# A change to a kernel

A Trainium2 kernel in raw Bass. Each change is traced through the code before it is run; then its result is given, and at the end why.

## The inputs

From the reference program:

~~~python
kernel_name = 'mk_xattn_ffn_d1_seqx_r4_2a1544'
~~~

The reference program's inputs, by name, type and shape:

~~~text
x: float32 [16, 100, 512]
ctx_2048: float32 [16, 361, 512]
L0_xattn_Wq: float32 [512, 512]
L0_xattn_bq: float32 [512]
L0_xattn_Wkv: float32 [512, 1024]
L0_xattn_bkv: float32 [1024]
L0_xattn_Wp: float32 [512, 512]
L0_xattn_bp: float32 [512]
L0_ffn_w13: float32 [2816, 512]
L0_ffn_w2: float32 [512, 1408]
L0_ffn_norm_w: float32 [1408]
~~~

## The kernel

This version passes the check below. Parts that the changes do not touch are left out, as marked.

~~~python
from contextlib import ExitStack
import numpy as np
import concourse.bass as bass
from concourse import mybir
F32, BF16, F16 = mybir.dt.float32, mybir.dt.bfloat16, mybir.dt.float16
I8, U8, U16, F32R = mybir.dt.int8, mybir.dt.uint8, mybir.dt.uint16, mybir.dt.float32r
ALU = mybir.AluOpType
ACT = mybir.ActivationFunctionType
X = mybir.AxisListType.X
P = 128
TOK, C, KEYS, H, HD = 1600, 512, 5776, 16, 32
FF = 1408
NK = C // P
NF = FF // P
NT = -(-TOK // P)
LAST = TOK - (NT - 1) * P
FULL = NT - 1
NU = -(-KEYS // P)
ULAST = KEYS - (NU - 1) * P
KP = NU * P
GH = 4
NG = H // GH
GC = GH * HD
PAIRT = 2 * FULL + 1
NA = H // 2 * PAIRT
PHASE = GH // 2 * PAIRT
PARTS = 3
WPARTS = 2
PV_PART = (0, 12, 24, 36, NU)
NPV = len(PV_PART) - 1
VT_LO = (0, 16, 32)
K_CAST, K_SPLIT, K_STORE = 1, 2, 3
LAG = 4
VRING = 4
PAD_SCORE = 1.0e30
CHUNK = 1536
CW = [min(CHUNK, KEYS - c) for c in range(0, KEYS, CHUNK)]
NC_ = len(CW)
ODD_HEAD_AT, EVEN_HEAD_AT = [1, 3, 5, 6, 8], [15, 16, 18, 20, 22]
OUT_AT = 7
NB = 4
BATCH = [list(range(b, min(b + NB, NU))) for b in range(0, NU, NB)]
NBT = len(BATCH)
WSP = 4
WP_AT = (NG - 1) * PHASE - 4
EARLY_W = {0: (NG - 1) * PHASE + 8, 1: NA - PAIRT + 2, 2: NA - PAIRT + 10}
DEEP = 4
FRONT = 4
DONE_CH = (NG - 1) * GC
ROWS_AT = [(NG - 1) * PHASE + 10 + 3 * t for t in range(NT)]
GSPLIT = 640
WPIECES = 8
BIAS_AT = 2
W2_SPLIT = [(0, 4), (4, 8), (8, NF)]
RING = 4
MAGIC = 12582912.0
Q_AFTER = {b: [b] if b < 9 else [] for b in range(NBT)}
Q_AFTER[NBT - 1] = list(range(9, NT))
Q_HEAD = 9
LN255 = float(np.log(255.0))
EPS = 1e-5
F16_UNIT = float(2.0 ** 24)
QSCALE = float(1.0 / np.sqrt(np.float32(HD)))
def plan_units():
    steps, start = {}, 0
    for g in range(1, NG):
        for u in range(NU):
            steps[g, u] = start + u - (u // 16 if g > 1 else u // 6)
        start = steps[g, NU - 1] + 7
    return steps
STEP_OF_UNIT = plan_units()
UNITS = {}
for _unit, _step in STEP_OF_UNIT.items():
    UNITS.setdefault(_step, []).append(_unit)
def tile_of(i):
    p, j = divmod(i, PAIRT)
    if j == 2 * FULL:
        return p, [(2 * p, FULL * P, LAST, 0), (2 * p + 1, FULL * P, LAST, LAST)]
    return p, [(2 * p + j // FULL, (j % FULL) * P, P, 0)]
class Chain:
    def __init__(self, eng, sem):
        self.eng, self.sem, self.n = eng, sem, 0
    def mark(self, ins):
        self.n += 1
        ins.then_inc(self.sem, 1)
    def sync(self):
        self.eng.wait_ge(self.sem, self.n)
    def link(self, ins):
        self.mark(ins)
        self.sync()
def build(nc, x, ctxt, ctxl, Wq, bq, Wkv, bkv, Wp, bp, w13T, w2T, norm_w, eye, Qd, Kd, Od, Rd, Bd, out):
    ctx = ExitStack()
    with ctx:
        def sb(name, shape, dt):
            return ctx.enter_context(nc.sbuf_tensor(name, shape, dt))
        def sem(name):
            return ctx.enter_context(nc.semaphore(name))
        ident = sb("ident", [P, P], F32)
        ones = sb("ones", [P, P], BF16)
        BK3 = sb("BK3", [P, C], BF16)
        BV = sb("BV", [P, NG], F32)
        SV = sb("SV", [P, NG], F32)
        VMX = sb("VMX", [P, 2, NBT], F32)
        VS3 = sb("VS3", [P, 2, 3], F32)
        SQN = sb("SQN", [P, NT, H], F32)
        SQP = sb("SQP", [P, H // 2], F32)
        ZB = sb("ZB", [P, NA], F32)
        RZ = sb("RZ", [P, NA], F32)
        MN = sb("MN", [P, 2, NC_], F32)
        MS = sb("MS", [P, 2, 1], F32)
        MJ = sb("MJ", [P, NC_], F32)
        st = sb("st", [P, 2, 8], F32)
        mv = sb("mv", [P, 2, 2], F32)
        sd = sb("sd", [P, 2, 2], F32)
        am = sb("am", [P, 3, H], F32)
        kam = sb("kam", [P, 2, 2, NB * GH], F32)
        sc = sb("sc", [P, DEEP, 16], F32)
        stage = ExitStack()
        def tmp(name, shape, dt, scope=stage):
            return scope.enter_context(nc.sbuf_tensor(name, [P] + shape, dt))[:]
        def ring(name, n, shape, dt, scope=stage):
            return [tmp(f"{name}{r}", shape, dt, scope) for r in range(n)]
        CT = ring("CT", RING, [NK, P], F32)
        KB = ring("KB", 2, [NB, GH, HD + 1], F32)
        VV = ring("VV", 2, [NB * P], F32)
        KI = tmp("KI", [NB, GC], I8)
        KD = tmp("KD", [NB, GC], F32)
        KE = tmp("KE", [NB, GC], F32)
        KS = tmp("KS", [NB, GH, P], BF16)
        VV += [tmp(f"VV{b}", [NB * P], F32) for b in range(2, 5)]
        VB = ring("VB", VRING, [NB * P], BF16)
        WG = tmp("WG", [NK, 2, GC], F32)
        VI = [tmp("VI0", [NU, GC], BF16)]
        KT, QT = [None, None], [None, None]
        for r in (1, 0):
            KT[r], QT[r] = tmp(f"KT{r}", [KEYS], BF16), tmp(f"QT{r}", [NT * P], BF16)
        with ExitStack() as early:
            BK = tmp("BK", [C], F32, early)
            BR = tmp("BR", [C], F32, early)
            BH = tmp("BH", [C], BF16, early)
            BM = tmp("BM", [C], BF16, early)
            BL = tmp("BL", [C], BF16, early)
            BQ = tmp("BQ", [C], F32, early)
            BP = tmp("BP", [C], F32, early)
            BPP = ring("BPP", PARTS, [C], BF16, early)
        S = ring("S", 2, [KP], F32)
        Pr = ring("Pr", 2, [NU // 2, P, 2], U8)
        PP = ring("PP", 2, [NU // 2, P], U16)
        with ExitStack() as early:
            VF = tmp("VF", [KP], F32, early)
        PT = ring("PT", 2, [NU, P], U16)
        VI.append(tmp("VI1", [NU, GC], BF16))
        with ExitStack() as early:
            WQ = tmp("WQ", [NK, C], F32, early)
            XT = ring("XT", 2, [C], F32, early)
            XN = ring("XN", 2, [C], F32, early)
            XNT = ring("XNT", 2, [NK, P], F32, early)
            QF = tmp("QF", [H, HD], F32, early)
            QS = ring("QS", 2, [H, P], BF16, early)
        KT.append(tmp("KT2", [KEYS], BF16))
        QT.append(tmp("QT2", [NT * P], BF16))
        with ExitStack() as early:
            VV += [tmp(f"VV{b}", [len(BATCH[b]) * P - (P - ULAST) * (b == NBT - 1)], F32, early) for b in range(5, NBT)]
        with ExitStack() as early:
            OL = ring("OL", 2, [DONE_CH], F32, early)
            XR = ring("XR", 2, [C], F32, early)
            XO = ring("XO", 2, [C], F32, early)
            OT = tmp("OT", [NK - 1, P], F32, early)
        XIF = [tmp("XIF0", [NK, P], F32R)]
        XI = [tmp("XI0", [C], BF16)]
        XB = ring("XB", 2, [C], F32)
        Y = tmp("Y", [C], F32)
        X1 = [tmp("X10", [C], F32)]
        XIT = tmp("XIT", [NK, P], BF16)
        OT3 = tmp("OT3", [P], F32)
        tmp("PADA", [16], F32)
        AO = tmp("AO", [NT, 2, 2 * HD], F32)
        stage.close()
        stage = ExitStack()
        ctx.enter_context(stage)
        WP = tmp("WP", [NK, C], F32, stage)
        with ExitStack() as unsplit:
            W13F = tmp("W13F", [NK, WPARTS, 2 * FF], F32, unsplit)
            W2F = tmp("W2F", [NF, WPARTS, C], F32, unsplit)[:, :, 1, :]
        W13 = tmp("W13", [NK, WPARTS, 2 * FF], F32R, stage)
        W2 = tmp("W2", [NF, WPARTS, C], F32R, stage)
        IQF = ring("IQF", 2, [NF, P], F32R, stage)
        WN = tmp("WN", [FF], F32, stage)
        G = tmp("G", [FF], F32, stage)
        GW = tmp("GW", [FF], F32, stage)
        IQ = tmp("IQ", [FF], BF16, stage)
        IQT = tmp("IQT", [NF, P], BF16, stage)
        YO = ring("YO", 2, [C], F32, stage)
        tmp("PAD", [1456], F32, stage)
        X1 += [tmp(f"X1{r}", [C], F32, stage) for r in range(1, DEEP)]
        XI.append(tmp("XI1", [C], BF16, stage))
        TG = tmp("TG", [FF], F32, stage)
        XIF.append(tmp("XIF1", [NK, P], F32R, stage))
        def halves(k):
            low = 0 if k == 2 else 1
            return W13[:, k, 1 - low, :], W13[:, k, low, :], W13F[:, k, low, :]
        PS = [ctx.enter_context(nc.psum_tensor(f"PS{i}", [P, CHUNK], F32)) for i in range(2)]
        PO = ctx.enter_context(nc.psum_tensor("PO", [P, C], F32))
        PK = ctx.enter_context(nc.psum_tensor("PK", [P, C], F32))
        names = """cst s_x0 s_x1 s_w s_sd s_xn s_tp s_tpe s_q s_qe s_qs s_qd0 s_qd1 s_wg s_wg1 s_bk s_b3 s_bv s_ku s_kve
                   s_kr s_kn s_ki s_kc s_k6 s_k8 s_kh s_kd s_kl s_kp s_vr s_v8 s_vt s_vg s_vi s_wp s_q0 s_ao s_qk s_ev s_mx s_exp s_pad s_pvp s_pv s_pve s_rz
                   s_nrm s_nr0 s_un s_ao0 s_ao1 s_dve s_act s_pool
                   r_ol0 r_ol1 r_x0 r_x1 r_b r_bp r_bd r_b3 r_tp r_ot r_pr r_xo r_st0 r_st1
                   f_tp f_tpe f_pr f_x1 f_xb0 f_xb1 f_sd1 f_sd1d f_xi f_xit
                   f_up0 f_up f_rl f_g f_ss f_sd2 f_sd2d f_gw f_iq f_iqt f_dn f_yo f_out0 f_out1 f_w0 f_w1 f_hi f_lo f_c f_wn f_fsc f_xif f_iqf""".split()
        M = {n: sem(n) for n in names}
# ... lines 212 to 220 left out
        def unit_rows(u):
            return ULAST if u == NU - 1 else P
        def unit_bank(g, u):
            if g == 0 or STEP_OF_UNIT[g, u] < 0:
                return (PO if u % 2 else PK)[:, 0:2 * GC]
            half = g * NU + u - first_of_step(g, u)
            return PK[:, half * 2 * GC:(half + 1) * 2 * GC]
        def rows(t):
            return LAST if t == FULL else P
        def first_of_step(g, u):
            a, b = UNITS[STEP_OF_UNIT[g, u]][0]
            return a * NU + b
        def last_of_step(g, u):
            a, b = UNITS[STEP_OF_UNIT[g, u]][-1]
            return a * NU + b
        dve_batches = {}
        for g in range(1, NG):
            for b, us in enumerate(BATCH):
                dve_batches.setdefault(STEP_OF_UNIT[g, us[-1]] + 2, []).append((g, b))
        v_step_of = {STEP_OF_UNIT[g, NU - 1] + 4: g for g in range(1, NG)}
        v_turns = {}
        for g in range(1, NG):
            for b in range(NBT):
                v_turns.setdefault(STEP_OF_UNIT[g, NU - 1] + 5 + b * 2 // 3, []).append((g, b))
        @block.sync
        def _(sp):
            def load_unit(g, u):
                k = g * NU + u
                n = unit_rows(u)
                if k >= RING:
                    sp.wait_ge(M["s_ku"], k - RING + 1)
                sp.dma_start(CT[k % RING][:, :, 0:n], ctxl if u == NU - 1 else ctxt[u]).then_inc(s_ct[k % RING], 16)
            def store_k(g, b):
                kb, us = g * NBT + b, BATCH[b]
                full = len(us) - (us[-1] == NU - 1)
                sp.wait_ge(M["s_kp"], kb + 1)
                sp.wait_ge(M["s_kh"], kb + 1)
                sp.dma_start(Kd[g, us[0] * P:(us[0] + full) * P].rearrange("(n p) h c -> p n (h c)", p=P),
                             KS[:, 0:full].rearrange("p n h c -> p n (h c)")).then_inc(M["s_kd"], 16)
                if full < len(us):
                    sp.dma_start(Kd[g, KEYS - ULAST:KEYS], KS[0:ULAST, full]).then_inc(M["s_kl"], 16)
            def load_wg(g):
                if g:
                    sp.wait_ge(M["s_ku"], g * NU)
                sp.dma_start(WG[:, :, 0, :], wkv_v[:, :, g * GC:(g + 1) * GC]).then_inc(M["s_wg"], 16)
                sp.dma_start(WG[:, :, 1, :], wkv_v[:, :, C + g * GC:C + (g + 1) * GC]).then_inc(M["s_wg1"], 16)
            def turn_v(g, b):
                kb, us = g * NBT + b, BATCH[b]
                sp.wait_ge(M["s_vg"], kb - NBT + 1)
                if b == 0 and g >= 2:
                    sp.wait_ge(M["s_pv"], PHASE * (g - 1))
                sp.dma_start_transpose(VI[g % 2][:, us[0]:us[-1] + 1, :],
                                       VB[kb % VRING][:, 0:len(us) * P]).then_inc(s_vb[kb % VRING], 16)
            def load_x(t):
                s = M[f"s_x{t % 2}"]
                if t >= 2:
                    sp.wait_ge(M["s_xn"], t - 1)
                if t < FULL:
                    sp.dma_start(XT[t % 2], x_v[t * P:(t + 1) * P, :]).then_inc(s, 16)
                else:
                    for part in range(2):
                        sp.dma_start(XT[t % 2][part * LAST:(part + 1) * LAST, :],
                                     x_v[t * P:TOK, :]).then_inc(s, 16)
# ... lines 284 to 299 left out
            def store_q(t):
                sp.wait_ge(M["s_qs"], t + 1)
                sp.dma_start(Qd[t * P:(t + 1) * P], QS[t % 2]).then_inc(M[f"s_qd{t % 2}"], 16)
# ... lines 303 to 312 left out
            for g in range(NG):
                sp.dma_start(BV[:, g:g + 1], bkv[C + g * GC:C + (g + 1) * GC].rearrange("(p a) -> p a", a=1)).then_inc(M["s_bv"], 16)
            load_x(2)
            sp.dma_start(BP, bp.partition_broadcast(P)).then_inc(M["r_b"], 16)
# ... lines 317 to 341 left out
            for s in range(3):
                for g, u in UNITS[s]:
                    load_unit(g, u)
            store_k(0, NBT - 2)
# ... lines 346 to 352 left out
            def store_out(p):
                sp.wait_ge(M["s_nrm"], p + 1)
                sp.dma_start(Od[:, 2 * HD * p:2 * HD * (p + 1)].rearrange("(t p) c -> p t c", p=P),
                             AO[:, :, p % 2, :]).then_inc(M[f"s_ao{p % 2}"], 16)
            def load_rows(t):
                if t == 0:
                    sp.wait_ge(M["s_ao0"], 16 * (H // 4 - 1))
                    sp.wait_ge(M["s_ao1"], 16 * (H // 4 - 1))
                if t >= 2:
                    sp.wait_ge(M["r_tp"], t - 1)
                sp.dma_start(OL[t % 2], Od[t * P:(t + 1) * P, 0:DONE_CH]).then_inc(M[f"r_ol{t % 2}"], 16)
            def load_x_rows(t):
                if t >= 2:
                    sp.wait_ge(M["r_pr"], t - 1)
                sp.dma_start(XR[t % 2][0:rows(t), :], x_v[t * P:t * P + rows(t), :]).then_inc(M[f"r_x{t % 2}"], 16)
            def store_rows(t):
                sp.wait_ge(M["r_xo"], t + 1)
                sp.dma_start(Rd[t * P:t * P + rows(t), :], XO[t % 2][0:rows(t), :]).then_inc(M[f"r_st{t % 2}"], 16)
            def load_base(t):
                sp.wait_ge(M[f"r_st{t % 2}"], 16 * (t // 2 + 1))
                sp.wait_ge(*((M["f_x1"], t - 1) if t >= 2 else (M["r_pr"], NT - 1 + (t == 0))))
                sp.dma_start(XB[t % 2][0:rows(t), :], Rd[t * P:t * P + rows(t), :]).then_inc(M[f"f_xb{t % 2}"], 16)
            def load_w13(k, e):
                cols = slice(e * 2 * FF // WSP, (e + 1) * 2 * FF // WSP)
                sp.dma_start(halves(k)[2][:, cols], w13T[k * P:(k + 1) * P, cols]).then_inc(M[f"f_w{k % 2}"], 16)
            def turn_tokens(t):
                n = rows(t)
                if t + 2 < NT:
                    load_base(t + 2)
                sp.wait_ge(M["f_xi"], t + 1)
                if t:
                    sp.wait_ge(M["f_xif"], t)
                sp.dma_start_transpose(XIT[:, :, 0:n], XI[t % 2][0:n, :]).then_inc(M["f_xit"], 16)
# ... lines 386 to 393 left out
            for i in range(NA):
                p, j = divmod(i, PAIRT)
                for g, u in UNITS.get(i + 3, []):
                    if u == 0:
                        load_wg(g)
                    load_unit(g, u)
                for g, b in dve_batches.get(i - K_STORE, []):
                    store_k(g, b)
                if j == OUT_AT and 0 < p < H // 2 - 1:
                    store_out(p - 1)
                if i + 3 in ROWS_AT:
                    load_rows(ROWS_AT.index(i + 3))
                if i + 1 in ROWS_AT:
                    load_x_rows(ROWS_AT.index(i + 1))
                if i - 2 in ROWS_AT:
                    store_rows(ROWS_AT.index(i - 2))
                if i == WP_AT:
                    sp.wait_ge(M["r_bd"], 16 * PARTS)
                    sp.wait_ge(M["s_kve"], NG * NU)
                    sp.dma_start(BK3[0:PARTS, :], Bd).then_inc(M["r_b3"], 16)
                if 0 <= i - WP_AT < NK:
# ... lines 415 to 419 left out
                if j in ODD_HEAD_AT:
                    load_head(2 * p + 1, ODD_HEAD_AT.index(j))
                if j in EVEN_HEAD_AT and p + 1 < H // 2:
                    load_head(2 * p + 2, EVEN_HEAD_AT.index(j))
                if i == NA - 2:
# ... lines 425 to 437 left out
            def load_w2(n):
                lo, hi = W2_SPLIT[n]
                sp.dma_start(W2F[:, lo:hi], w2T[lo * P:hi * P].rearrange("(k p) c -> p k c", p=P)).then_inc(s_w2[n], 16)
# ... lines 441 to 465 left out
            sp.wait_ge(M["f_out1"], 16 * (NT // 2))
        @block.tensor
        def _(pe):
            def unit(g, u, slices=range(NK)):
                k = g * NU + u
                n = unit_rows(u)
                if 0 in slices:
                    pe.wait_ge(s_ct[k % RING], 16 * (k // RING + 1))
                    if u == 0:
                        pe.wait_ge(M["s_wg"], 16 * (g + 1))
                        pe.wait_ge(M["s_wg1"], 16 * (g + 1))
                    done = first_of_step(g, u) if g and STEP_OF_UNIT[g, u] >= 0 else k - 1
                    if done > 0:
                        pe.wait_ge(M["s_kve"], done)
                bank = unit_bank(g, u)
                for c in slices:
                    for d in range(2 * (c % 2), 2 * (c % 2) + 2):
                        if c < 2:
                            pe.matmul(bank[0:n, 0:GC], CT[k % RING][:, d, 0:n], WG[:, d, 0, :], start=(d == 0), stop=False)
                        else:
                            last = pe.matmul(bank[:, GC:GC + n], WG[:, d, 1, :], CT[k % RING][:, d, 0:n],
                                             start=(d == 0), stop=(d == NK - 1))
                    if c == 1:
                        if k == 0:
                            pe.wait_ge(M["s_b3"], 1)
                        pe.matmul(bank[0:n, 0:GC], ones[:, 0:n], BK3[:, g * GC:(g + 1) * GC], start=False, stop=True)
                if NK - 1 in slices:
                    last.then_inc(M["s_ku"], 1)
            pe.wait_ge(M["cst"], 1)
            def x_transpose(t):
                pe.wait_ge(M["s_xn"], t + 1)
                if t:
                    pe.wait_ge(M["s_tpe"], t)
                for c in range(NK):
                    last = pe.transpose(PS[0][:, c * P:(c + 1) * P], XN[t % 2][:, c * P:(c + 1) * P], ident[:, :])
                last.then_inc(M["s_tp"], 1)
            def query(t):
                pe.wait_ge(M["s_tpe"], t + 1)
                if t == 0:
                    pe.wait_ge(M["s_w"], 16 * 2)
                if t:
                    pe.wait_ge(M["s_qe"], t)
                for c in range(NK):
                    last = pe.matmul(PS[1][:, 0:C], XNT[t % 2][:, c, :], WQ[:, c, :],
                                     start=(c == 0), stop=(c == NK - 1))
                last.then_inc(M["s_q"], 1)
            for b in range(NBT):
                for u in BATCH[b]:
                    unit(0, u)
                if b == 0:
                    pe.wait_ge(M["s_bk"], 16 * 2)
                    x_transpose(0)
                for t in Q_AFTER[b]:
                    query(t)
                    if t + 1 < NT:
                        x_transpose(t + 1)
            def scores(i, c):
                n = NC_ * i + c
                _, segs = tile_of(i)
                if c == 0:
                    for h, *_r in segs:
                        pe.wait_ge(s_kt[h % 3], 16 * NC_ * (h // 3 + 1))
                        if h == 0 and i < Q_HEAD:
                            pe.wait_ge(M["s_q0"], 16)
                        else:
                            pe.wait_ge(s_qt[h % 3], 16 * (h // 3 + 1))
                if n == 1:
                    pe.wait_ge(M["s_qe"], NT)
                if n >= 2:
                    pe.wait_ge(M["s_ev"], n - 1)
                for f in range(0, CW[c], 512):
                    w = min(512, CW[c] - f)
                    for h, q0, r, p0 in segs:
                        last = pe.matmul(PS[n % 2][p0:p0 + r, f:f + w], QT[h % 3][0:PARTS * HD, q0:q0 + r],
                                         KT[h % 3][0:PARTS * HD, c * CHUNK + f:c * CHUNK + f + w],
                                         start=True, stop=True)
                last.then_inc(M["s_qk"], 1)
            def values(i, part):
                _, segs = tile_of(i)
                g = i // PHASE
                h = segs[0][0] % GH
                w = HD * len(segs)
                pe.wait_ge(M["s_un"], NPV * i + part + 1)
                if part == 0:
                    if i % PHASE == 0:
                        for r in range(VRING if g else 0):
                            pe.wait_ge(s_vb[r], 16 * (NBT * g // VRING))
                        pe.wait_ge(M["s_vi"], 16 * len(VT_LO))
                    pe.wait_ge(*((M["s_pve"], i) if i else (M["s_kve"], NU)))
                for u in range(*PV_PART[part:part + 2]):
                    last = pe.matmul(PO[:, 0:w], PT[i % 2][:, u, :].bitcast(F16),
                                     VI[g % 2][:, u, h * HD:h * HD + w], start=(u == 0), stop=(u == NU - 1))
                last.then_inc(M["s_pv"] if part == NPV - 1 else M["s_pvp"], 1)
            def rows_turn(t, k):
                if k == 0:
                    pe.wait_ge(M[f"r_ol{t % 2}"], 16 * (t // 2 + 1))
                    pe.wait_ge(*((M["r_xo"], t) if t else (M["s_kve"], NG * NU)))
                last = pe.transpose(PK[:, k * P:(k + 1) * P], OL[t % 2][:, k * P:(k + 1) * P], ident[:, :])
                if k == NK - 2:
                    last.then_inc(M["r_tp"], 1)
            def rows_product(t, piece):
                n, cols = rows(t), slice(piece // NK * (C // 2), (piece // NK + 1) * (C // 2))
                k = piece % NK
                if piece == 0:
                    pe.wait_ge(M["s_wp"], NK)
                    pe.wait_ge(M["r_ot"], t + 1)
                if k < NK - 1:
                    for half in range(0, P, n):
                        pe.matmul(PK[0:n, cols], OT[:, k, half:half + n], WP[:, k, cols],
                                  start=(k == 0 and half == 0), stop=False)
                    return
                if piece == NK - 1:
                    if t == 0:
                        pe.wait_ge(M["r_b3"], 16)
                    pe.wait_ge(M[f"r_x{t % 2}"], 16 * (t // 2 + 1))
                pe.matmul(PK[0:n, cols], ident[0:n, 0:n], XR[t % 2][0:n, cols], start=False, stop=False)
                last = pe.matmul(PK[0:n, cols], ones[:, 0:n], BK3[:, cols], start=False, stop=True)
                if piece == 2 * NK - 1:
                    last.then_inc(M["r_pr"], 1)
            def front_turn(t):
                if t == 0:
                    pe.wait_ge(M["s_nr0"], 1)
                pe.wait_ge(*((M["f_x1"], t) if t else (M["r_xo"], NT)))
                pe.transpose(PK[:, 0:P], AO[:, t].rearrange("p a c -> p (a c)"), ident[:, :]).then_inc(M["f_tp"], 1)
            def project(t):
                n = rows(t)
                pe.wait_ge(M["f_tpe"], t + 1)
                if t:
                    pe.wait_ge(M["f_x1"], t)
                if t >= 4:
                    pe.wait_ge(M["f_yo"], t - 3)
                for half in range(0, P, n):
                    last = pe.matmul(PK[0:n, :], OT3[:, half:half + n], WP[:, NK - 1, :], start=(half == 0),
                                     stop=(half + n == P))
                last.then_inc(M["f_pr"], 1)
            for i in range(NA):
                units = UNITS.get(i, [])
                for c in range(NC_):
                    scores(i, c)
                    if i >= LAG:
                        values(i - LAG, c)
                    if i == NA - 2 and c == NC_ - 1:
                        front_turn(0)
                    if i == NA - 1 and c == 0:
                        project(0)
                    work = [(unit_, k) for unit_ in units for k in range(NK)]
                    for unit_, k in work[c * len(units):(c + 1) * len(units)]:
                        unit(*unit_, [k])
                    if c < NK - 1 and i in ROWS_AT:
                        rows_turn(ROWS_AT.index(i), c)
                    if i - 1 in ROWS_AT:
                        rows_product(ROWS_AT.index(i - 1), c)
                    if i - 2 in ROWS_AT:
                        for piece in [[4], [5], [6, 7], []][c]:
                            rows_product(ROWS_AT.index(i - 2), piece)
            def transposes(t):
                if t == 3:
                    pe.wait_ge(M["s_pve"], NA)
                if t == FRONT:
                    pe.wait_ge(M["s_nrm"], H // 2)
                pe.wait_ge(M["f_tpe"], t)
                pe.transpose(PO[:, 0:P], AO[:, t].rearrange("p a c -> p (a c)"), ident[:, :]).then_inc(M["f_tp"], 1)
            def expand(t, half):
                n = rows(t)
                XF = XIF[t % 2]
                if half == 0:
                    pe.wait_ge(M["f_xif"], t + 1)
                if t:
                    pe.wait_ge(M["f_g" if half else "f_rl"], t)
                cols = range(0, FF, 512)
                for f, c in [(f, c) for c in range(NK) for f in cols] if t == 0 else [(f, c) for f in cols for c in range(NK)]:
                    w = min(512, FF - f)
                    if t == 0 and half == 0 and f == 0:
                        pe.wait_ge(M["f_lo"], c + 1)
                    for a in range(WPARTS):
                        last = pe.matmul(PS[half][0:n, f:f + w], XF[:, c, 0:n],
                                         W13[:, c, a, half * FF + f:half * FF + f + w],
                                         start=(c == 0 and a == 0), stop=(c == NK - 1 and a == WPARTS - 1))
                last.then_inc(M["f_up" if half else "f_up0"], 1)
            def last_values(i):
                for c in range(NPV):
                    values(i, c)
            last_values(NA - 4)
            front_turn(1)
            project(1)
            last_values(NA - 3)
            pe.wait_ge(M["s_ev"], NC_ * NA)
            expand(0, 0)
            last_values(NA - 2)
            front_turn(2)
            expand(0, 1)
            last_values(NA - 1)
            for s in range(2, NT + 3):
                if s < NT:
                    project(s)
                if s - 1 < NT:
                    expand(s - 1, 0)
                if s == NT:
                    expand(s - 1, 1)
                if 0 <= s - 3:
                    t, n = s - 3, rows(s - 3)
                    pe.wait_ge(M["f_iqf"], t + 1)
                    if t == 0:
                        pe.wait_ge(M["f_lo"], NK + len(W2_SPLIT))
                    if s < NT:
                        pe.wait_ge(M["f_x1"], s + 1)
                    else:
                        pe.wait_ge(M["f_yo"], t)
                    for k in range(NF):
                        for a in range(WPARTS):
                            last = pe.matmul(PK[0:n, :], IQF[t % 2][:, k, 0:n], W2[:, k, a, :],
                                             start=(k == 0 and a == 0), stop=(k == NF - 1 and a == WPARTS - 1))
                    last.then_inc(M["f_dn"], 1)
                if s + 1 < NT:
                    transposes(s + 1)
                if s - 1 < NT - 1:
                    expand(s - 1, 1)
        @block.scalar
        def _(act):
            def unit_out(g, u):
                k = g * NU + u
                n = unit_rows(u)
                kb = g * NBT + u // NB
                act.wait_ge(M["s_ku"], last_of_step(g, u) + 1 if g and STEP_OF_UNIT[g, u] >= 0 else k + 1)
                if u % NB == 0:
                    if kb >= 2:
                        act.wait_ge(M["s_kr"], kb - 1)
                    if g >= 2:
                        act.wait_ge(M["s_vg"], (g - 2) * NBT + u // NB + 1)
                if k == 0:
                    act.wait_ge(M["s_bv"], 16 * NG)
                bank = unit_bank(g, u)
                act.activation(KB[kb % 2][0:n, u % NB, :, 0:HD], bank[0:n, 0:GC].rearrange("p (h d) -> p h d", d=HD), ACT.Copy)
                v_to = VV[u // NB][:, u % NB * P:u % NB * P + n] if g else VF[:, u * P:u * P + n]
                act.activation(v_to, bank[:, GC:GC + n], ACT.Identity, bias=BV[:, g:g + 1]).then_inc(M["s_kve"], 1)
            def k_round(g, b):
                kb, n = g * NBT + b, len(BATCH[b])
                act.wait_ge(M["s_kn"], kb + 1)
                act.activation(KI[:, 0:n, :].rearrange("p n (h d) -> p n h d", d=HD), KB[kb % 2][:, 0:n, :, 0:HD],
                               ACT.Copy, scale=127.0).then_inc(M["s_ki"], 1)
                act.wait_ge(M["s_ki"], kb + 1)
                if kb:
                    act.wait_ge(M["s_kp"], kb)
                act.activation(KE[:, 0:n, :], KI[:, 0:n, :], ACT.Copy).then_inc(M["s_kc"], 1)
            def k_high(g, b):
                kb, n = g * NBT + b, len(BATCH[b])
                if kb:
                    act.wait_ge(M["s_kd"], 16 * kb)
                if b == 0 and g:
                    act.wait_ge(M["s_kl"], 16 * g)
                for a, (full, done) in enumerate(((KD, "s_k6"), (KE, "s_k8"))):
                    act.wait_ge(M[done], kb + 1)
                    top = full[:, 0:n, :].bitcast(BF16).rearrange("p n (h d w) -> p n h d w", d=HD, w=2)[:, :, :, :, 1]
                    last = act.activation(KS[:, 0:n, :, a * HD:(a + 1) * HD], top, ACT.Copy)
                last.then_inc(M["s_kh"], 1)
            act.wait_ge(M["cst"], 1)
            def x_sqrt(t):
                act.wait_ge(M["s_sd"], t + 1)
                act.activation(sd[:, t % 2, 0:1], mv[:, t % 2, 1:2], ACT.Sqrt).then_inc(M["s_act"], 1)
            def x_transposed(t):
                act.wait_ge(M["s_tp"], t + 1)
                if t >= 2:
                    act.wait_ge(M["s_q"], t - 1)
                act.activation(XNT[t % 2].rearrange("p a b -> p (a b)"), PS[0][:, 0:C], ACT.Copy).then_inc(M["s_tpe"], 1)
            def value_ints(n):
                lo = VT_LO[n]
                hi = VT_LO[n + 1] if n + 1 < len(VT_LO) else NU
                act.wait_ge(M["s_vr"], 1)
                eight = Pr[0].rearrange("p t q b -> p (t q b)").bitcast(I8)[:, lo * P:hi * P]
                act.activation(eight, VF[:, lo * P:hi * P], ACT.Copy, scale=VS3[:, 0, 2:3]).then_inc(M["s_v8"], 1)
                act.wait_ge(M["s_v8"], n + 1)
                act.activation(VI[1][:, lo:hi, :].rearrange("p u c -> p (u c)"), eight, ACT.Copy).then_inc(M["s_vt"], 1)
            x_sqrt(0)
            x_sqrt(1)
            for b in range(NBT):
                for u in BATCH[b]:
                    unit_out(0, u)
                for t in Q_AFTER[b][:1]:
                    if t + 2 < NT:
                        x_sqrt(t + 2)
                if b == 0:
                    x_transposed(0)
                if b >= 2:
                    k_high(0, b - 2)
                if b:
                    k_round(0, b - 1)
# ... lines 752 to 764 left out
            def values_out(i):
                p, segs = tile_of(i)
                j = i % PAIRT
                act.wait_ge(M["s_pv"], i + 1)
                if p == 0 and j == 2 * FULL:
                    act.wait_ge(M["s_ao"], 1)
                if j == 0 and p >= 2:
                    act.wait_ge(M[f"s_ao{p % 2}"], 16 * (p // 2))
                if len(segs) == 1:
# ... lines 774 to 779 left out
            def rows_turned(t):
                act.wait_ge(M["r_tp"], t + 1)
                if t:
                    act.wait_ge(M["r_pr"], t)
                act.activation(OT, PK[:, 0:DONE_CH].rearrange("p (a b) -> p a b", b=P), ACT.Copy).then_inc(M["r_ot"], 1)
            def rows_out(t):
                n = rows(t)
                act.wait_ge(M["r_pr"], t + 1)
                if t >= 2:
                    act.wait_ge(M[f"r_st{t % 2}"], 16 * (t // 2))
                act.activation(XO[t % 2][0:n, :], PK[0:n, :], ACT.Copy).then_inc(M["r_xo"], 1)
            for u in UNITS[0]:
                unit_out(*u)
            def transposed(t):
                act.wait_ge(M["f_tp"], t + 1)
                if t:
                    act.wait_ge(M["f_pr"], t)
                act.activation(OT3, (PK if t < 3 else PO)[:, 0:P], ACT.Copy).then_inc(M["f_tpe"], 1)
            def root(t):
                n = rows(t)
                act.wait_ge(M["f_sd1"], t + 1)
                act.activation(sd[0:n, 0, 0:1], mv[0:n, 0, 1:2], ACT.Sqrt).then_inc(M["f_sd1d"], 1)
            for i in range(NA):
# ... lines 803 to 822 left out
                for g, b in dve_batches.get(i - K_CAST, []):
                    k_round(g, b)
                for u in UNITS.get(i + 1, []):
                    unit_out(*u)
                if i - 1 in ROWS_AT:
                    rows_out(ROWS_AT.index(i - 1))
                if i + 1 in ROWS_AT:
                    rows_turned(ROWS_AT.index(i + 1))
            def split_w2(n):
                lo, hi = W2_SPLIT[n]
                act.wait_ge(s_w2[n], 16)
                act.wait_ge(M["f_hi"], NK + n)
                act.activation(W2[:, lo:hi, 0, :], W2F[:, lo:hi], ACT.Copy).then_inc(M["f_hi"], 1)
# ... lines 836 to 861 left out
        def _(v):
            chain = Chain(v, M["s_dve"])
            link = chain.link
            link(v.memset(ones[:, :], 1.0))
            for a in range(2):
                link(v.memset(KB[a], 127.0e-8))
# ... lines 868 to 882 left out
            def batch(g, b):
# ... lines 884 to 887 left out
                K_ = kam[:, kb % 2]
                v.wait_ge(M["s_kve"], g * NU + us[-1] + 1)
                if kb >= 2:
                    v.wait_ge(M["s_k6"], kb - 1)
                chain.mark(v.tensor_reduce(K_[:, 0, 0:n * GH], KB[kb % 2][:, 0:n].rearrange("p n h d -> p (n h) d"),
                                           X, ALU.max, apply_absolute_value=True))
                yield
                vals = VV[b][:, 0:w] if g else VF[:, us[0] * P:us[0] * P + w]
                chain.mark(v.tensor_reduce(VMX[:, g % 2, b:b + 1], vals, X, ALU.max, apply_absolute_value=True))
                yield
                chain.sync()
# ... lines 899 to 901 left out
            def v_step(g):
                T = VS3[:, g % 2]
                link(v.tensor_reduce(T[:, 0:1], VMX[:, g % 2, :], X, ALU.max))
                link(v.tensor_scalar(T[:, 1:2], T[:, 0:1], 1.0 / 127.0, 1e-8, ALU.mult, ALU.max))
                link(v.tensor_scalar(SV[:, g:g + 1], T[:, 1:2], F16_UNIT, None, ALU.mult))
                v.reciprocal(T[:, 2:3], T[:, 1:2]).then_inc(M["s_vr"], 1)
                v.wait_ge(M["s_vr"], g + 1)
            def layernorm(t):
                j = t % 2
                v.wait_ge(M[f"s_x{j}"], 16 * (t // 2 + 1) + (16 if t == FULL else 0))
                link(v.bn_stats(st[:, j, 0:6], XT[j]))
                link(v.bn_aggr(mv[:, j, :], st[:, j, 0:6]))
                v.tensor_scalar(mv[:, j, 1:2], mv[:, j, 1:2], EPS, None, ALU.add).then_inc(M["s_sd"], 1)
                v.wait_ge(M["s_act"], t + 1)
                link(v.reciprocal(sd[:, j, 1:2], sd[:, j, 0:1]))
                if t >= 2:
                    v.wait_ge(M["s_tp"], t - 1)
                v.tensor_scalar(XN[j], XT[j], mv[:, j, 0:1], sd[:, j, 1:2], ALU.subtract, ALU.mult).then_inc(M["s_xn"], 1)
            def finish(stages):
                for _ in stages:
                    pass
# ... lines 923 to 925 left out
            def query(t):
# ... lines 927 to 932 left out
                v.wait_ge(M["s_qe"], t + 1)
                link(v.tensor_reduce(am[:, 0, :], QF, X, ALU.max, apply_absolute_value=True))
                link(v.tensor_scalar(am[:, 1, :], am[:, 0, :], 1.0 / 127.0, 1e-8 / QSCALE, ALU.mult, ALU.max))
                v.tensor_scalar(SQN[:, t, :], am[:, 1, :], -QSCALE / 127.0, None, ALU.mult)
                link(v.reciprocal(am[:, 2, :], am[:, 1, :]))
                link(v.tensor_tensor(QF, QF, am[:, 2, :].unsqueeze(2).to_broadcast([P, H, HD]), ALU.mult))
                link(v.tensor_scalar(QF, QF, MAGIC, None, ALU.add))
                if t >= 2:
                    v.wait_ge(M[f"s_qd{j}"], 16 * (t // 2))
                v.tensor_scalar(QS[j][:, :, 0:PARTS * HD].rearrange("p h (a d) -> p h a d", a=PARTS),
                                QF.unsqueeze(2).to_broadcast([P, H, PARTS, HD]), -MAGIC, None,
                                ALU.add).then_inc(M["s_qs"], 1)
            for b in range(NBT):
# ... lines 946 to 955 left out
            for m in range(2):
                sl = slice(m * LAST, (m + 1) * LAST)
                last = v.tensor_copy(SQP[sl, :], SQN[sl, FULL, :].rearrange("p (a b) -> p a b", b=2)[:, :, m])
                link(last)
            def add_residual(t):
                n = rows(t)
                v.wait_ge(M[f"f_xb{t % 2}"], 16 * (t // 2 + 1))
                v.wait_ge(M["f_pr"], t + 1)
                v.tensor_tensor(X1[t % DEEP][0:n, :], PK[0:n, :], XB[t % 2][0:n, :], ALU.add).then_inc(M["f_x1"], 1)
            def token_stats(t):
                n, q = rows(t), t % DEEP
                v.wait_ge(M["f_x1"], t + 1)
                link(v.bn_stats(st[0:n, 0, 0:6], X1[q][0:n, :]))
                link(v.bn_aggr(mv[0:n, 0, :], st[0:n, 0, 0:6]))
                v.tensor_scalar(mv[0:n, 0, 1:2], mv[0:n, 0, 1:2], EPS, None, ALU.add).then_inc(M["f_sd1"], 1)
            v.wait_ge(M["r_bd"], 16 * PARTS)
            for i in range(NA):
# ... lines 973 to 977 left out
                for c in range(NC_):
# ... lines 979 to 986 left out
                    if c == 1:
# ... lines 988 to 993 left out
                        if i == NA - PAIRT + FULL + FRONT + 2:
                            done = slice(NA - PAIRT, NA - PAIRT + FULL + FRONT)
                            v.reciprocal(RZ[:, done], ZB[:, done]).then_inc(M["s_rz"], 1)
                        if i % PAIRT == 4 and i > PAIRT:
                            pr = i // PAIRT - 1
                            v.reciprocal(RZ[:, pr * PAIRT:(pr + 1) * PAIRT],
                                         ZB[:, pr * PAIRT:(pr + 1) * PAIRT]).then_inc(M["s_rz"], 1)
                    if i == NA - 1 and c == NC_ - 2:
                        v.wait_ge(M["r_st1"], 16 * (NT // 2))
                        add_residual(0)
# ... lines 1004 to 1007 left out
            def low_part(k):
                high, low, full = halves(k)
                v.wait_ge(M["f_hi"], k + 1)
                v.wait_ge(M["f_lo"], k)
                v.tensor_tensor(low, full, high.bitcast(F32), ALU.subtract).then_inc(M["f_lo"], 1)
            def split_w2(n):
                lo, hi = W2_SPLIT[n]
                v.wait_ge(M["f_hi"], NK + n + 1)
                v.wait_ge(M["f_lo"], NK + n)
                v.tensor_tensor(W2[:, lo:hi, 1, :], W2F[:, lo:hi], W2[:, lo:hi, 0, :].bitcast(F32),
                                ALU.subtract).then_inc(M["f_lo"], 1)
            def quantise_tokens(t):
                n, q = rows(t), t % DEEP
                S_ = sc[0:n, q, :]
                v.wait_ge(M["f_sd1d"], t + 1)
                link(v.reciprocal(sd[0:n, 0, 1:2], sd[0:n, 0, 0:1]))
                link(v.tensor_scalar(Y[0:n, :], X1[q][0:n, :], mv[0:n, 0, 0:1], sd[0:n, 0, 1:2],
                                     ALU.subtract, ALU.mult))
                link(v.tensor_reduce(S_[:, 8:9], Y[0:n, :], X, ALU.max, apply_absolute_value=True))
                link(v.tensor_scalar(S_[:, 9:10], S_[:, 8:9], 1e-5, None, ALU.max))
                link(v.tensor_scalar(S_[:, 0:1], S_[:, 9:10], 1.0 / 127.0, None, ALU.mult))
# ... lines 1029 to 1034 left out
            def ffn_out(t):
                n = rows(t)
                v.wait_ge(M["f_dn"], t + 1)
                if t >= 2:
                    v.wait_ge(M["f_out%d" % (t % 2)], 16 * (t // 2))
                v.scalar_tensor_tensor(YO[t % 2][0:n, :], PK[0:n, :], sc[0:n, t % DEEP, 1:2], X1[t % DEEP][0:n, :],
                                       ALU.mult, ALU.add).then_inc(M["f_yo"], 1)
            def hidden(t):
                n = rows(t)
                S_ = sc[0:n, t % DEEP, :]
# ... lines 1045 to 1056 left out
                v.wait_ge(M["f_gw"], t + 1)
                link(v.tensor_reduce(S_[:, 5:6], GW[0:n, :], X, ALU.max, apply_absolute_value=True))
                v.wait_ge(M["f_ss"], 2 * t + 2)
                v.tensor_scalar(S_[:, 3:4], S_[:, 2:3], 1.0 / FF, EPS, ALU.mult, ALU.add).then_inc(M["f_sd2"], 1)
# ... lines 1061 to 1088 left out
            for s in range(1, NT + 3):
                if s < NT:
                    token_stats(s)
                    quantise_tokens(s)
                if 0 <= s - 3 and s != NT:
                    ffn_out(s - 3)
                if s - 1 < NT:
# ... lines 1096 to 1099 left out
        def _(gp):
            link = Chain(gp, M["s_pool"]).link
            def k_scale(g, b):
                kb, n = g * NBT + b, len(BATCH[b])
                m = n * GH
                gp.wait_ge(M["s_kr"], kb + 1)
                KA = KB[kb % 2][:, 0:n].rearrange("p n h d -> p (n h) d")[:, :, 0:HD]
                gp.tensor_tensor(KA, KA, kam[:, kb % 2, 1, 0:m].unsqueeze(2).to_broadcast([P, m, HD]),
                                 ALU.mult).then_inc(M["s_kn"], 1)
            def k_parts(g, b):
# ... lines 1110 to 1114 left out
                if kb:
                    gp.wait_ge(M["s_kh"], kb)
                gp.tensor_tensor(v3(KD), v3(KE), kam[:, kb % 2, 0, 0:m].unsqueeze(2).to_broadcast([P, m, HD]),
                                 ALU.mult).then_inc(M["s_k6"], 1)
                gp.wait_ge(M["s_k6"], kb + 1)
                gp.tensor_tensor(v3(KE), v3(KD), top(KD), ALU.subtract).then_inc(M["s_k8"], 1)
                gp.wait_ge(M["s_k8"], kb + 1)
                if kb:
                    gp.wait_ge(M["s_kd"], 16 * kb)
                if b == 0 and g:
                    gp.wait_ge(M["s_kl"], 16 * g)
                gp.tensor_tensor(KS[:, 0:n, :, 2 * HD:3 * HD].rearrange("p n h d -> p (n h) d"), v3(KE), top(KE),
                                 ALU.subtract).then_inc(M["s_kp"], 1)
            def v_quant(g, b):
                k = g * NBT + b
                us = BATCH[b]
                w = (len(us) - 1) * P + unit_rows(us[-1])
                q = VV[b][:, 0:w]
                if b == 0:
                    gp.wait_ge(M["s_vr"], g + 1)
                link(gp.tensor_scalar(q, q, VS3[:, g % 2, 2:3], MAGIC, ALU.mult, ALU.add))
                if k >= NBT + VRING:
                    gp.wait_ge(s_vb[k % VRING], 16 * ((k - NBT) // VRING))
                gp.tensor_scalar(VB[k % VRING][:, 0:w], q, 1.0, -MAGIC, ALU.mult, ALU.add).then_inc(M["s_vg"], 1)
            def bias_part(part):
                if part == 0:
                    gp.wait_ge(M["r_b"], 16)
                gp.tensor_scalar(BPP[part], BP, 1.0, 0.0, ALU.mult, ALU.add).then_inc(M["r_bp"], 1)
                if part < PARTS - 1:
                    gp.wait_ge(M["r_bp"], part + 1)
                    link(gp.tensor_tensor(BP, BP, BPP[part], ALU.subtract))
            def scale_wp(k):
                gp.wait_ge(M["f_c"], 16 * NK)
                gp.wait_ge(M["s_vr"], NG)
                gp.tensor_scalar(WP[:, k, :], WP[:, k, :], SV[:, k:k + 1], 1.0, ALU.mult, ALU.mult).then_inc(M["s_wp"], 1)
            def normalise(p):
# ... lines 1151 to 1156 left out
                for m in range(2):
                    w = a[:, lo:FULL, m * HD:(m + 1) * HD]
                    link(gp.tensor_tensor(w, w, r[:, m * FULL + lo:(m + 1) * FULL].unsqueeze(2).to_broadcast([P, FULL - lo, HD]),
                                          ALU.mult))
                w = a[:, FULL, :]
                gp.tensor_tensor(w, w, r[:, 2 * FULL:2 * FULL + 1].to_broadcast([P, 2 * HD]),
                                 ALU.mult).then_inc(M["s_nrm"], 1)
            def normalise_front():
                a = AO[:, :, (H // 2 - 1) % 2, :]
                gp.wait_ge(M["s_pve"], NA - PAIRT + FULL + FRONT)
                gp.wait_ge(M["s_rz"], H // 2)
                gp.wait_ge(M["s_nrm"], H // 2 - 1)
                for m in range(2):
                    w = a[:, 0:FRONT, m * HD:(m + 1) * HD]
                    r = RZ[:, NA - PAIRT + m * FULL:NA - PAIRT + m * FULL + FRONT]
                    last = gp.tensor_tensor(w, w, r.unsqueeze(2).to_broadcast([P, FRONT, HD]), ALU.mult)
                last.then_inc(M["s_nr0"], 1)
            def unpack(i, part):
                t0, t1 = PV_PART[part] // 2, PV_PART[part + 1] // 2
                if part == 0:
                    gp.wait_ge(s_tr[i % 2], 16 * (i // 2 + 1))
                if i >= 2:
                    gp.wait_ge(*((M["s_pv"], i - 1) if part == NPV - 1 else (M["s_pvp"], (NPV - 1) * (i - 2) + part + 1)))
                gp.tensor_copy(PT[i % 2][:, 2 * t0:2 * t1, :].rearrange("p (t b) q -> p t b q", b=2),
                               PP[i % 2][:, t0:t1, :].bitcast(U8).rearrange("p t (q b) -> p t b q", b=2)).then_inc(M["s_un"], 1)
            def split_w13(k, e):
                cols = slice(e * 2 * FF // WPIECES, (e + 1) * 2 * FF // WPIECES)
                high, low, full = [half[:, cols] for half in halves(k)]
                gp.wait_ge(M[f"f_w{k % 2}"], 16 * WSP * (k // 2 + 1))
                if e < WPIECES - 1:
                    link(gp.tensor_scalar(high, full, 1.0, 0.0, ALU.mult, ALU.add))
                    link(gp.tensor_tensor(low, full, high.bitcast(F32), ALU.subtract))
                else:
                    gp.tensor_scalar(high, full, 1.0, 0.0, ALU.mult, ALU.add).then_inc(M["f_hi"], 1)
                    gp.wait_ge(M["f_hi"], k + 1)
                    gp.tensor_tensor(low, full, high.bitcast(F32), ALU.subtract).then_inc(M["f_lo"], 1)
# ... lines 1193 to 1203 left out
            for g in range(1, NG):
                end = STEP_OF_UNIT[g, NU - 1]
                for b, us in enumerate(BATCH):
                    step = STEP_OF_UNIT[g, us[-1]] + 2
                    todo += [(step + 1, k_scale, (g, b)), (step + 2, k_parts, (g, b)),
                             (end + 4.95 + b * 2 / 3, v_quant, (g, b))]
            todo += [(WP_AT + 6.15 + k, scale_wp, (k,)) for k in range(NK)]
            todo += [(i + 2.3 + 0.2 * part, unpack, (i, part)) for i in range(NA) for part in range(NPV)]
            todo += [(PAIRT * (p + 1) + LAG + 1, normalise, (p,)) for p in range(H // 2 - 1)]
            todo += [(step + WSP + 1 + e, split_w13, (k, e)) for k, step in EARLY_W.items() if k < 2
                     for e in range(WPIECES)]
            todo += [(NA - PAIRT + FULL + FRONT + LAG + 0.15, normalise_front, ())]
            for _, work, args in sorted(todo, key=lambda w: w[0]):
                work(*args)
            def widen_tokens(t):
                n = rows(t)
                if t >= 2:
                    gp.wait_ge(M["f_up"], t - 1)
                gp.wait_ge(M["f_xit"], 16 * (t + 1))
                gp.tensor_scalar(XIF[t % 2][:, :, 0:n], XIT[:, :, 0:n], 1.0, 0.0, ALU.mult, ALU.add).then_inc(M["f_xif"], 1)
# ... lines 1224 to 1242 left out
_INS = ["x", "ctxt", "ctxl", "Wq", "bq", "Wkv", "bkv", "Wp", "bp", "w13T", "w2T", "norm_w", "eye"]
def kernel(x, ctx_2048, L0_xattn_Wq, L0_xattn_bq, L0_xattn_Wkv, L0_xattn_bkv, L0_xattn_Wp, L0_xattn_bp,
# ... lines 1245 to 1259 left out
    args = [nc.dram_tensor(n, arrays[n].shape, F32, kind="ExternalInput").ap() for n in _INS]
    scratch = [
        nc.dram_tensor("q_rows", (NT * P, H, P), BF16, kind="Internal").ap(),
        nc.dram_tensor("k_rows", (NG, KEYS, GH, P), BF16, kind="Internal").ap(),
        nc.dram_tensor("attn_out", (NT * P, C), F32, kind="Internal").ap(),
        nc.dram_tensor("base_rows", (NT * P, C), F32, kind="Internal").ap(),
        nc.dram_tensor("bias_rows", (PARTS, C), BF16, kind="Internal").ap(),
    ]
    out = nc.dram_tensor("out", (TOK, C), F32, kind="ExternalOutput").ap()
# ... lines 1269 to 1272 left out
~~~

## The check

Each version is built for the chip and then run in the instruction-level simulator with its race detector on. The run must end, and the outputs must be finite and agree with the reference within bounds. A version can fail by a data race, a semaphore race, a deadlock, NaN or inf, wrong values, a read of memory that it has not written, or a refusal by the build. The simulator fills memory that was never written with NaN and refuses most reads of bytes that still belong to an earlier tile.

## Change 1, to the kernel above

~~~diff
--- before.py
+++ after.py
@@ -72,6 +72,8 @@
 UNITS = {}
 for _unit, _step in STEP_OF_UNIT.items():
     UNITS.setdefault(_step, []).append(_unit)
+SPARE_STEPS = [i for i in range(NA) if i not in UNITS and i < ROWS_AT[0]]
+SPARE, SPARE_ROWS = 4, 8
 def tile_of(i):
     p, j = divmod(i, PAIRT)
     if j == 2 * FULL:
@@ -598,6 +600,11 @@
                     last = pe.matmul(PK[0:n, :], OT3[:, half:half + n], WP[:, NK - 1, :], start=(half == 0),
                                      stop=(half + n == P))
                 last.then_inc(M["f_pr"], 1)
+            def spare(n, cols):
+                w = cols.stop - cols.start
+                for _ in range(n):
+                    pe.matmul(PK[:, cols], ones[:, :], ones[:, :].unsqueeze(1).to_broadcast([P, w // P, P]),
+                              start=True, stop=True)
             for i in range(NA):
                 units = UNITS.get(i, [])
                 for c in range(NC_):
@@ -611,8 +618,15 @@
                     work = [(unit_, k) for unit_ in units for k in range(NK)]
                     for unit_, k in work[c * len(units):(c + 1) * len(units)]:
                         unit(*unit_, [k])
+                    if c == NK - 2 and i in ROWS_AT:
+                        spare(SPARE_ROWS, slice(DONE_CH, C))
                     if c < NK - 1 and i in ROWS_AT:
                         rows_turn(ROWS_AT.index(i), c)
+                    if c < NK - 2 and i in ROWS_AT:
+                        spare(SPARE_ROWS, slice(DONE_CH, C))
+                    if i in SPARE_STEPS and (c > 1 or i - 1 in SPARE_STEPS):
+                        pe.wait_ge(M["s_kve"], NU + sum(step < i for step in STEP_OF_UNIT.values()))
+                        spare(SPARE, slice(2 * GC, C))
                     if i - 1 in ROWS_AT:
                         rows_product(ROWS_AT.index(i - 1), c)
                     if i - 2 in ROWS_AT:
~~~

### Trace

1. Hunks in order.
 - Module level: adds `SPARE_STEPS`, `SPARE = 4` and `SPARE_ROWS = 8`, computed from `UNITS`, `NA` and `ROWS_AT`.
 - Tensor block: adds `spare(n, cols)`, which issues `n` matmuls of `ones` by a broadcast of `ones` into `PK[:, cols]`, with start and stop both set.
 - PE loop, rows steps: calls `spare(8, 384:512)` before `rows_turn` at c = 2 and after it at c = 0 and 1.
 - PE loop, spare steps: adds a wait on `s_kve`, then `spare(4, 256:512)`.
 No buffer, semaphore or increment is new. PK is 512 fp32 per partition, one 2 KiB bank.

2. Constants by hand. TOK = 1600 gives NT = 13, FULL = 12, LAST = 64. KEYS = 5776 gives NU = 46. PAIRT = 25, NA = 200, PHASE = 50, GC = 128, DONE_CH = 384.
 `ROWS_AT` is 160, 163, ..., 196.
 `plan_units`: g = 1 runs from 0 to 45 - 7 = 38. The next start is 45, and g = 2 runs to 45 + 45 - 2 = 88. The next start is 95, and g = 3 runs to 138. No step is skipped inside a group, because u - u//6 and u - u//16 advance by 0 or 1.
 So `SPARE_STEPS` is 39..44, 89..94 and 139..159. `NA`, `ROWS_AT` and `UNITS` are all defined above the new lines.

3. Operands. `ones` is a [128,128] bf16 SBUF tensor. `link(v.memset(ones[:, :], 1.0))` writes it whole, and it is allocated in `ctx`, outside the stage scopes, so later tiles do not take its bytes. PE waits `cst` before its first work, and the passing matmuls read `ones[:, 0:n]` with n = 128. The line that increments `cst` is left out, but the DVE memset comes first and `link` waits for it.
 The moving operand is [128, 2, 128] for cols 256:512 and [128, 1, 128] for 384:512. That is 256 or 128 columns, within 512 and one bank. A zero step on a free dimension is an ordinary element step, with partitions still on dim 0. Both operands are bf16 and the output is fp32 PSUM, which is TensorE's legal target.
 The output view is 2-D with 256 columns against a 3-D moving view. Element counts agree. The printed code has no other matmul with that rank difference, and the Trainium skill does not say that ranks must agree. A small doubt about the builder remains.

4. Does a spare matmul overwrite unit data that ACT has not read? `unit_bank` puts units of g >= 1 in PK cols 0:256 or 256:512. ACT reads them in `unit_out`, whose second activation does `.then_inc(M["s_kve"], 1)`.
 At i = 39 the first spare is at c = 2, since 38 is not a spare step. It waits for `NU + sum(step < 39)` = 46 + 46 = 92, all units of g = 0 and 1. At i = 44 the sum is still 46, because g = 2 starts at 45. At i = 89 the value is 138, and at 139..159 it is 184. All are reachable counts, and only ACT increments `s_kve`, in unit order.
 The wait therefore covers every reader of PK by then, whole bank included, so a bank collision between TensorE and ACT is excluded too. Other PK readers (`rows_turned`, `rows_out`, `transposed`, `add_residual`, `ffn_out`) come from step 160 on.

5. Can the added wait deadlock? PE at step 39, c = 2 needs `unit_out` for step 38, which ACT issues in its iteration 37 (`UNITS.get(i + 1, [])`). That `unit_out` waits `s_ku`, whose last increment is on slice 3 of the step-38 units. `work[c * len(units):(c + 1) * len(units)]` finishes all slices by c = 3 of step 38, before the wait.
 What ACT does earlier in iteration 37 is partly left out (803-822). The passing unit at step 38 already waits, at c = 0, for the units of step 37, which ACT evacuates in iteration 36. So ACT's prefix in iteration 36 cannot need PE past step 38, c = 0. The new wait grants iteration 37 two chunks more than the same distance. The printed part, `k_round` on `s_kn`, hangs on DVE and GpSimd work for units whose steps are several earlier.
 Steps 89 and 139 have the same spacing after 88 and 138. In later spare steps the value has already been met. No cycle shows in the printed lines.

6. Does `start=True` disturb an open accumulation in PK? The Trainium skill's PSUM page says a first matmul clears the written bits over the whole bank in the quadrants it writes, leaving data. In spare steps no unit is open, by step 5. Unit work at 45 or 95 starts its own groups.
 In rows steps, take t = 0. `rows_turn` runs at 160. Pieces 0..3 of `rows_product` run at 161 and 4..7 at 162, with piece 7 at c = 2. The next rows step is 163. For t = 12 the steps are 196, 197 and 198. So no product group is open at 160 + 3t.
 The transposes are single writes and never accumulate later. Their data stays under cleared bits, and the three transposes already clear one another's bits.

7. Does the rows spare race with ACT? At c = 0, `rows_turn(t, 0)` first waits `r_xo >= t` (or `s_kve >= 184` for t = 0), which is after `rows_out(t - 1)` has read PK. The spare follows it on PE. At c = 1 it is the same.
 At c = 2 the spare is placed before `rows_turn(t, 2)`, whose transpose carries `r_tp`. ACT's `rows_turned` waits `r_tp >= t + 1`. The Trainium skill's tensor page states that matmuls start and complete in program order, so all 24 spares are finished when `r_tp` rises. No spare follows until 163, where `r_xo` guards again. This is why the c = 2 call stands ahead of the transpose.

8. Do garbage values survive into a result? A spare leaves 128.0 in cols 384:512 or 256:512. `rows_turned` copies only `PK[:, 0:DONE_CH]`, cols 0:384, which the three transposes fill. Spare cols 384:512 do not touch them.
 Piece 0 starts cols 0:256. Piece 4 has k = 0 and half = 0, so it starts cols 256:512 and overwrites the 128.0. For t = 12, n = 64, two halves accumulate after that start, on the same 64 partitions that `rows_out` reads.
 After step 159, PK cols 256:512 are rewritten by the transpose at k = 2 or by piece 4 before any read. For g = 2 and 3, the unit groups start with `d == 0`.

9. PE neighbours. Between spares and `scores` or `values` there are only different banks: PS0 and PS1 take three banks each, PO takes one, PK takes one. Open `values` groups in PO are not cleared by a start in PK, since the zero region is one bank. All are full-array matmuls or match existing row counts.

10. Weighing. The riskiest access is the spare write into the upper half of PK just after a unit group. It is closed by `pe.wait_ge(M["s_kve"], NU + sum(...))`. In rows steps the placement before the `r_tp` transpose closes it. The remaining doubts are the 2-D output against a 3-D moving view and the unseen ACT lines. The forecast is a pass.

Verdict before the run: it passes the check (chance of passing: 88 in 100).

### Result

The version passed the check. It also gave the right result on a Trainium2 chip.

## Why change 1 passed

A near version failed with a data race:

~~~text
PsumBankConflict: PSUM bank conflict (core 0): PE WRITE(PK) and the earlier Activation READ(PK) both use PSUM bank 7, partitions 0-31, and nothing orders them: the earlier instruction is Activation instruction #378 and engine PE is only synchronized with Activation instructions through #374.
Prior Instruction I-20730 : ACT Activation out=[dt.float32@VV11_set+128:[[144, 128], [1, 16]]] in=[dt.float32@PK_set+128:[[512, 128], [1, 16]], dt.float32@BV_set+1:[[4, 128], [1, 1]], 1, 0] func=ActivationFunctionType.Identity  update:S[s_kve]++1
[cut]
~~~

From that version to this one:

~~~diff
--- before.py
+++ after.py
@@ -74,5 +74,5 @@
     UNITS.setdefault(_step, []).append(_unit)
 SPARE_STEPS = [i for i in range(NA) if i not in UNITS and i < ROWS_AT[0]]
-SPARE, SPARE_ROWS = 4, 6
+SPARE, SPARE_ROWS = 4, 8
 def tile_of(i):
     p, j = divmod(i, PAIRT)
@@ -619,9 +619,12 @@
                     for unit_, k in work[c * len(units):(c + 1) * len(units)]:
                         unit(*unit_, [k])
+                    if c == NK - 2 and i in ROWS_AT:
+                        spare(SPARE_ROWS, slice(DONE_CH, C))
                     if c < NK - 1 and i in ROWS_AT:
                         rows_turn(ROWS_AT.index(i), c)
-                    if i in ROWS_AT:
+                    if c < NK - 2 and i in ROWS_AT:
                         spare(SPARE_ROWS, slice(DONE_CH, C))
-                    if i in SPARE_STEPS:
+                    if i in SPARE_STEPS and (c > 1 or i - 1 in SPARE_STEPS):
+                        pe.wait_ge(M["s_kve"], NU + sum(step < i for step in STEP_OF_UNIT.values()))
                         spare(SPARE, slice(2 * GC, C))
                     if i - 1 in ROWS_AT:
~~~

It could most easily have broken where a spare matmul first follows a unit group in PK. Unit 45 of group 1 sits at step 38, with its keys and values in PK columns 0:256. ACT reads them in `unit_out`. Spares write columns 256:512, disjoint columns of the same bank, and the Trainium skill's PSUM page says bank and quadrant count, not addresses.

The near version issued `spare(SPARE, slice(2 * GC, C))` in every chunk of a spare step with no wait. Its message shows ACT #378 reading PK at offset 128, 16 columns wide, into `VV11` with bias `BV_set+1`: that is group 1's last unit, whose ULAST is 16. PE was ordered only through #374. The PE instruction is not named; likely it is a spare of step 39.

Here `pe.wait_ge(M["s_kve"], NU + sum(step < i for step in STEP_OF_UNIT.values()))` demands 46 + 46 = 92, and that very ACT instruction carries the 92nd `s_kve` increment. The condition `c > 1 or i - 1 in SPARE_STEPS` only delays the first spare.

In rows steps the c = 2 spare stands ahead of the transpose carrying `r_tp`, so ACT's `rows_turned` read is ordered after it. The near version's spares after that transpose would be a second conflict (not run).

The trace in hindsight. The forecast was right. Step 4 decided it: the `s_kve` wait at 92 covers the last PK reader, bank collision included, which is the ACT read in the near version's message. Step 7 closes the other risk, the rows steps, by the place of the c = 2 spare. Recounted: spare steps 39..44, 89..94 and 139..159; waits 92, 138 and 184; 24 spares per rows step. The result settles step 3's doubt on a 2-D output against a 3-D moving view and step 5's on a deadlock. Step 5 rested partly on left-out ACT lines and step 3 on the left-out `cst` increment.

To carry over. When filler matmuls are added to a PSUM bank that another engine evacuates, check that a wait covers that engine's last read of the bank before the first filler, even for disjoint columns, and that no filler follows the instruction whose increment releases the next reader until a wait shows that this reader is done.
